# A change to a kernel

A Trainium2 kernel in raw Bass. Each change is traced through the code before it is run; then its result is given, and at the end why.

## The inputs

From the reference program:

~~~python
kernel_name = 'mk_adaln_d2_jaxref_r8_059e0f'
~~~

The reference program's inputs, by name, type and shape:

~~~text
L0_attn_x: float32 [1, 2048, 128]
L0_attn_norm_g: float32 [128]
L0_attn_norm_b: float32 [128]
L0_attn_qw: float32 [128, 128]
L0_attn_kw: float32 [128, 128]
L0_attn_vw: float32 [128, 128]
L0_attn_ow: float32 [128, 128]
L0_attn_ob: float32 [128]
L0_attn_ffn_norm_g: float32 [128]
L0_attn_ffn_norm_b: float32 [128]
L0_attn_w1: float32 [256, 128]
L0_attn_b1: float32 [256]
L0_attn_w2: float32 [128, 256]
L0_attn_b2: float32 [128]
L0_ffn_w_router: float32 [128, 8]
L0_ffn_w1: float32 [8, 128, 512]
L0_ffn_b1: float32 [8, 512]
L0_ffn_w2: float32 [8, 512, 128]
L0_ffn_b2: float32 [8, 128]
L0_c: float32 [1, 128]
L0_wmod: float32 [128, 768]
L1_attn_W_in: float32 [512, 128]
L1_attn_conv_w: float32 [256, 1, 4]
L1_attn_conv_b: float32 [256]
L1_attn_A_log: float32 [256, 16]
L1_attn_W_dt: float32 [256, 64]
L1_attn_b_dt: float32 [256]
L1_attn_W_B: float32 [16, 128]
L1_attn_W_C: float32 [16, 128]
L1_attn_W_out: float32 [128, 256]
L1_ffn_w_freq_real: float32 [128, 128]
L1_ffn_w_freq_imag: float32 [128, 128]
L1_ffn_bias: float32 [128]
L1_c: float32 [1, 128]
L1_wmod: float32 [128, 768]
~~~

## The kernel

This version passes the check below. Parts that the changes do not touch are left out, as marked.

~~~python
from contextlib import ExitStack
import numpy as np
import concourse.bass as bass
from concourse import mybir
ALU = mybir.AluOpType
ACT = mybir.ActivationFunctionType
AX = mybir.AxisListType
F32 = mybir.dt.float32
F32R = mybir.dt.float32r
BF16 = mybir.dt.bfloat16
P = 128
T = 2048
D = 128
TC = 512
NC = T // TC
NJ = TC // P
HEADS = 16
DH = D // HEADS
E = 8
HID = 512
NK = HID // P
NG = 6
NS = 16
DI = 256
ND = DI // P
TAPS = 4
RANK = 64
EPS = 1e-5
NP = NS // 2
NR = DH // 2
NCB = 4
AHEAD = 12
HALO = TAPS - 1
# ... lines 34 to 39 stand in the diff
def build(nc, a, out):
    ctx = ExitStack()
    with ctx:
        def sb(name, shape, dt=F32):
            return ctx.enter_context(nc.sbuf_tensor(name, shape, dt))
        def ps(name):
            return ctx.enter_context(nc.psum_tensor(name, [P, TC], F32))
        def sem(name):
            return ctx.enter_context(nc.semaphore(name))
        cols = sb("cols", [P, len(COLS)])
        ident = sb("ident", [P, P])
# ... lines 51 to 59 left out
        w_cx = sb("w_cx", [P, ND, TAPS, P])
        w_dt = sb("w_dt", [P, ND, P])
        w_bc = sb("w_bc", [P, 96])
        w_out = sb("w_out", [P, ND, P])
        a_neg = sb("a_neg", [P, ND, NS])
# ... lines 65 to 68 left out
        mhalf = sb("mhalf", [P, NJ])
        X = sb("X", [P, NC * NJ, D])
        ln_st = sb("ln_st", [P, NJ, 6])
        ln_mv = sb("ln_mv", [P, NJ, 2])
        ln_ve = sb("ln_ve", [P, NJ])
        ln_rs = sb("ln_rs", [P, NJ])
        ln_x = sb("ln_x", [P, NJ, D])
        wts = sb("wts", [P, NL, P])
# ... lines 77 to 114 left out
        S = sbe("S", [P, DH, TC])
# ... lines 116 to 126 left out
        h2h = sb("h2h", [P, NL, TC], F32R)
        h2l = sb("h2l", [P, NL, TC], F32R)
# ... lines 129 to 136 left out
        dA = sb("dA", [P, 2 * 2 * ND, TC])
        Hs = sb("Hs", [P, 2 * ND, TC])
        Zev = sb("Zev", [P, 2 * ND, TC])
        ZS = sb("ZS", [P, 2 * ND, TC])
        Crow = sb("Crow", [P, 2 * NCB, TC])
        BCf = sb("BCf", [96, 2, TC])
        y2 = sb("y2", [P, ND, TC])
        cmp_ = y2[:, 1, :].rearrange("p (k t i j) -> p k t i j", k=2, t=NJ, i=E)
        gz = sb("gz", [P, 2 * ND, TC])
        xc = sb("xc", [P, ND, TC])
        dt = sb("dt", [P, 2 * ND, TC])
        u = sb("u", [P, 2 * ND, TC])
        P1 = y2[0:96, 0, 0:TC // 2].bitcast(BF16)
        ST = sb("ST", [96, 2, TC], BF16)
        HL = sb("HL", [P, ND, NS])
        Acc = sb("Acc", [P, 2, 2 * ND, TC])
        outb = h2T[:, :].rearrange("p (j d) -> p j d", j=NJ)
        pO, pY0, pY1, pB = (ps(n) for n in ("pO", "pY0", "pY1", "pB"))
# ... lines 155 to 158 left out
        pY = [pY0, pY1]
        PS = pH + pY
# ... lines 161 to 163 left out
            return ap.rearrange("p (j d) -> p j d", j=NJ)
        def half_of(t, c):
            return t[:, ND * (c % 2):ND * (c % 2) + ND, 0:WIDTHS[c]]
        def blocks(c):
            return WIDTHS[c] // P
        def rows_of(t, c):
            first = sum(WIDTHS[:c]) // P
            return t[:, first:first + blocks(c), :]
# ... lines 172 to 189 stand in the diff
            silu_c_ready mod_mm set_cb set_dve set_pool w_hi h2_hi h2_lo fr_mm fr_sb fft_mm fft_w exp_A neg_A
            ln_stats ln_rstd ln_xn ln_tr ln_evac conv_w
            gn_m gn_mm gn_v gn_r gn_ready xn_ready
            att_pick att_qkv att_sq att_hi att_lo att_ss att_nr att_r att_rb att_rbs att_vp
            att_kb att_qb att_qs att_u att_sc att_zo att_zs att_ow att_x2
            ffn_h ffn_silu ffn_o ffn_x3 ffn_tok ffn_x1
            moe_rt moe_lg moe_ex moe_w moe_wt moe_wts moe_bias moe_xb moe_h moe_g moe_g2 moe_acc
            mam_hist mam_xp mam_zp mam_gz mam_dtp mam_bc mam_bcs mam_xc mam_dt mam_u
            mam_st mam_cd mam_bB mam_ub mam_dA mam_sc mam_z mam_zs  mam_y mam_y2 mam_o mam_x
# ... lines 199 to 202 left out
        mam_s = [sem(f"mam_s{i}") for i in range(2)]
        NSM, NAT, NFF, NMO, NMA = 6, 2, 2, 5, 10
        c_rows = nc.dram_tensor("c_rows", (NL, NS, TC), F32).ap()
        block = ctx.enter_context(nc.Block())
        def later_stages():
            def inner(p):
                c, k = divmod(p, NP)
                tail, front = c - 1, c + 1
                plan = []
                if 0 <= tail:
                    plan += [(1, "mid", "gate", tail), (2, "A", "project", tail), (2, "end", "tail_x", tail),
                             (2, "end", "ln_stats", tail), (3, "C", "ln_turn", tail, 2),
                             (3, "end", "bias", tail), (4, "B", "fft", tail)]
                if 0 <= front < NL:
                    plan += [(4, "mid", "ln_stats", front), (5, "U", "ln_turn", front, 1),
                             (5, "A", "x_part", front, 0), (5, "B", "rows", front), (6, "A", "x_part", front, 1),
                             (6, "B", "dt_part", front, 0), (6, "C", "dt_part", front, 1), (7, "mid", "step", front)]
                if c >= 0:
                    plan += [(1, "A", "z_part", c, 0), (1, "B", "z_part", c, 1)]
                for q in range(1, NL):
                    at = k - (p + AHEAD - 3 * (q - 1))
                    plan += [(at, "mid", "ln_stats", q), (at + 1, "A", "ln_turn", q, 0),
                             (at + 1, "B", "route", q), (at + 2, "A", "turn", q), (at + 2, "B", "weigh", q)]
                return [stage for when, *stage in plan if when == k]
            yield (-AHEAD - 1, [("B", "route", 0)])
            first = {-AHEAD: [("C", "turn", 0)], 1 - AHEAD: [("A", "weigh", 0)]}
            for p in range(-AHEAD, NL * NP):
# ... lines 230 to 237 stand in the diff
        @block.sync
        def _(sp):
            sp.dma_start(cols[:, :], a["cols"]).then_inc(s["ld_small"], 16)
            xv = a["x"].rearrange("(c j p) d -> c p j d", c=NC, j=NJ)
            for c in range(NC):
                sp.dma_start(X[:, c * NJ:(c + 1) * NJ, :], xv[c]).then_inc(ld_x[c], 16)
                if c == 0:
                    sp.dma_start(ident[:, :], a["ident"]).then_inc(s["ld_small"], 16)
# ... lines 246 to 254 left out
            for n, t in (("w_in", w_in), ("w_dt", w_dt), ("w_bc", w_bc), ("w_out", w_out), ("a_log", a_neg),
                         ("w_freq", w_freq), ("conv_row", w_cx), ("part_row", part_row), ("later", later), ("dft", dft)):
                src = a[n].to_broadcast([P, ND, TAPS, P]) if n == "conv_row" else a[n]
                sp.dma_start(t[:], src).then_inc(s["ld_mam"], 16)
            ov = out.rearrange("(b p) d -> p b d", p=P)
            def store(c):
                sp.wait_ge(s["fft_x"], c + 1)
                sp.dma_start(rows_of(ov, c), outb[:, 0:blocks(c), :]).then_inc(s["out_done"], 16)
            for c in range(NL):
                w = WIDTHS[c]
# ... lines 265 to 267 left out
                for k in range(NP):
                    p = NP * c + k
                    if p >= NCB:
                        sp.wait_ge(s["mam_z"], 2 * (p - NCB + 1))
                    rows = c_rows[c:c + 1, 2 * k:2 * k + 2, 0:w].to_broadcast([P, 2, w])
                    q = p % NCB
                    sp.dma_start(Crow[:, 2 * q:2 * q + 2, 0:w], rows).then_inc(mam_c[q], 16)
                if c:
                    store(c - 1)
            store(NL - 1)
            sp.wait_ge(s["out_done"], 16 * NL)
        @block.gpsimd
        def _(pool):
            chain = [0]
            def link(ins):
                ins.then_inc(s["pool_chain"], 1)
# ... lines 284 to 294 stand in the diff
                                             ALU.subtract, ALU.mult)
                ins.then_inc(s["ln_xn"], 1)
                L[0] += 1
            def gn(g):
                pool.wait_ge(s["gn_v"], g + 1)
                pool.tensor_tensor(gn_rs[:, :], gn_ve[:, :], mhalf[:, 0:1], ALU.pow).then_inc(s["gn_r"], 1)
            done = {"mam_z": 0, "mam_zs": 0}
            def output(p, o):
# ... lines 303 to 309 stand in the diff
                    Z = Acc[:, c % 2, part, 0:w]
                    if c >= 2:
                        pool.wait_ge(s["mam_y2"], 2 * (c - 1))
                else:
                    Z = [Zev, ZS][p % 2][:, part, 0:w]
                    if p >= 2 and o == 0 and sums(p - 2):
                        pool.wait_ge(mam_s[p % 2], 16 * sums(p - 2))
                if o == 0:
                    pool.wait_ge(mam_c[p % NCB], 16 * (p // NCB + 1))
                pool.wait_ge(s["mam_sc"], 2 * m + 2)
                pool.tensor_tensor(Z, Hs[:, 2 * o:2 * o + 2, 0:w],
                                   Crow[:, 2 * (p % NCB) + o:2 * (p % NCB) + o + 1, 0:w].to_broadcast([P, ND, w]),
                                   ALU.mult).then_inc(s["mam_z"], 1)
                done["mam_z"] = m + 1
            def add_up(p):
                c, k = divmod(p, NP)
                if alone(p) or k == 0:
                    return
                w = WIDTHS[c]
                pool.wait_ge(s["mam_z"], 2 * p + 2)
                if sums(p - 1):
                    pool.wait_ge(mam_s[(p - 1) % 2], 16 * sums(p - 1))
                pool.dma_start(Acc[:, c % 2, :, 0:w], [Zev, ZS][p % 2][:, :, 0:w], accum_op=ALU.add).then_inc(mam_s[p % 2], 16)
            link(pool.memset(mhalf[:, :], -0.5))
            pool.memset(ones[:, :], 1.0).then_inc(s["set_pool"], 1)
            for c in range(NC):
                jj = slice(c * NJ, (c + 1) * NJ)
                pool.wait_ge(s["ln_stats"], c + 1)
                link(pool.tensor_scalar(ln0_ve[:, jj], ln0_mv[:, jj, 1], EPS, None, ALU.add))
                pool.tensor_tensor(ln0_rs[:, jj], ln0_ve[:, jj], mhalf[:, :], ALU.pow).then_inc(s["ln_rstd"], 1)
            L[0] = NC
            gn(0)
            def expert_weights(q):
# ... lines 343 to 347 left out
                pool.tensor_tensor(w_e2[:, part, :], w_e2[:, part, :], gb.to_broadcast([P, E * NK // NC, P]),
                                   ALU.mult).then_inc(s["set_pool"], 1)
                part = slice(E // NC * q, E // NC * (q + 1))
                pool.wait_ge(s["w_hi"], q + 1)
                pool.tensor_tensor(w_e1l[:, part, :], w_e1[:, part, :], w_e1h[:, part, :].bitcast(F32),
                                   ALU.subtract).then_inc(s["set_pool"], 1)
                if q == 0:
                    pool.tensor_tensor(b_e2[:, :, :], b_e2[:, :, :], gb.to_broadcast([P, NJ, P]),
                                       ALU.mult).then_inc(s["set_pool"], 1)
            pool.wait_ge(s["ld_mam"], 16 * NMA)
            pool.tensor_copy(sel[:, :], part_row[:, :]).then_inc(s["set_pool"], 1)
            for d in range(ND):
                pool.tensor_tensor(w_cx[:, d, :, :], w_cx[:, d, :, :], w_in[:, d:d + 1, :].to_broadcast([P, TAPS, P]),
                                   ALU.mult).then_inc(s["conv_w"], 1)
            for c in range(NC):
                for r in range(NR):
# ... lines 364 to 368 left out
                    pool.tensor_tensor(ZA[:, :, :], Qsb[:, 2 * (R % 2):2 * (R % 2) + 2, :], S[:, 2 * r:2 * r + 2, :],
                                       ALU.mult).then_inc(s["att_zo"], 1)
# ... lines 371 to 380 left out
            pool.tensor_tensor(w_out[:, :, :], w_out[:, :, :], gates[:, 2:3, :].to_broadcast([P, ND, P]),
                               ALU.mult).then_inc(s["set_pool"], 1)
            ln(0)
            def bias(c):
# ... lines 385 to 387 left out
                J = blocks(c)
                pool.tensor_tensor(outb[:, 0:J, :], rows_of(X, c), bias_row[:, None, :].to_broadcast([P, J, D]),
                                   ALU.add).then_inc(s["fft_b"], 1)
            def route(c):
                w = WIDTHS[c]
                pool.wait_ge(s["h2_hi"], c + 1)
                pool.wait_ge(s["ln_evac"], E0[c])
                pool.tensor_tensor(h2l[:, c, 0:w], h2T[:, 0:w], h2h[:, c, 0:w].bitcast(F32),
                                   ALU.subtract).then_inc(s["h2_lo"], 1)
                done["h2_lo"] = c + 1
            def rows(c):
                w = WIDTHS[c]
                st, bc = ST[:, c % 2, 0:w], BCf[:, c % 2, 0:w]
                pool.wait_ge(s["mam_bcs"], c + 1)
                pool.wait_ge(s["ln_xn"], L[0])
# ... lines 403 to 405 left out
                link(pool.tensor_copy(st, bc))
                link(pool.tensor_tensor(st[32:64, :], bc[32:64, :], st[32:64, :], ALU.subtract))
                link(pool.tensor_tensor(P1[64:96, 0:w], bc[64:96, :], st[64:96, :], ALU.subtract))
                link(pool.tensor_tensor(bc[64:96, :], bc[64:96, :], st[64:96, :], ALU.subtract))
                pool.tensor_tensor(st[64:96, :], bc[64:96, :], P1[64:96, 0:w], ALU.subtract).then_inc(s["mam_st"], 1)
                pool.wait_ge(s["mam_st"], c + 1)
            def gate(c):
                if not summed(c):
                    return
                w, p = WIDTHS[c], NP * (c + 1) - 1
                pool.wait_ge(mam_s[p % 2], 16 * sums(p))
                pool.wait_ge(s["mam_gz"], ND * (c + 1))
                if c:
                    pool.wait_ge(s["mam_o"], c)
                pool.tensor_tensor(Acc[:, c % 2, 0:2, 0:w], Acc[:, c % 2, 0:2, 0:w], Acc[:, c % 2, 2:4, 0:w],
                                   ALU.add).then_inc(s["mam_zs"], 1)
                pool.wait_ge(s["mam_zs"], c + 1)
                done["mam_zs"] = c + 1
                for d in range(ND):
                    pool.tensor_tensor(y2[:, d, 0:w], Acc[:, c % 2, d, 0:w], half_of(gz, c)[:, d, :],
                                       ALU.mult).then_inc(s["mam_y2"], 1)
# ... lines 427 to 434 stand in the diff
                run(stages, False)
                if 0 <= p < NL * NP:
                    output(p, 1)
                    add_up(p)
                run(stages, True)
        @block.vector
        def _(vec):
            chain = [0]
            L = [0]
            def link(ins):
                ins.then_inc(s["vec_chain"], 1)
                chain[0] += 1
                vec.wait_ge(s["vec_chain"], chain[0])
            def sig(ins, name, count):
                ins.then_inc(s[name], 1)
                vec.wait_ge(s[name], count)
            def ln_stats(c):
                Xc = rows_of(X, c)
                vec.wait_ge(s["ln_xn"], L[0])
                L[0] += 1
                for j in range(blocks(c)):
                    ins = vec.bn_stats(ln_st[:, j, :], Xc[:, j, :])
                link(ins)
# ... lines 458 to 463 stand in the diff
                vec.scalar_tensor_tensor(gn_me[:, 1:2], gn_mv[:, 0:1], gn_mv[:, 0:1], gn_mv[:, 1:2],
                                         ALU.mult, ALU.add).then_inc(s["gn_m"], 1)
                vec.wait_ge(s["gn_mm"], g + 1)
                link(vec.tensor_copy(gn_g[:, :], pO[:, 0:2]))
                link(vec.scalar_tensor_tensor(gn_ve[:, :], gn_g[:, 0:1], gn_g[:, 0:1], gn_g[:, 1:2],
                                              ALU.mult, ALU.subtract))
                vec.tensor_scalar(gn_ve[:, :], gn_ve[:, :], -1.0, EPS, ALU.mult, ALU.add).then_inc(s["gn_v"], 1)
                vec.wait_ge(s["gn_r"], g + 1)
                link(vec.tensor_tensor(gn_sb[:, 0:1], gn_rs[:, :], col(gamma), ALU.mult))
                link(vec.scalar_tensor_tensor(gn_sb[:, 1:2], gn_g[:, 0:1], gn_sb[:, 0:1], col(beta),
                                              ALU.mult, ALU.subtract))
                vec.tensor_scalar(gn_sb[:, 1:2], gn_sb[:, 1:2], -1.0, None, ALU.mult).then_inc(s["gn_ready"], 1)
            def ln0_stats(c):
                vec.wait_ge(ld_x[c], 16)
                for j in range(c * NJ, (c + 1) * NJ):
                    ins = vec.bn_stats(ln0_st[:, j, :], X[:, j, :])
                link(ins)
                for j in range(c * NJ, (c + 1) * NJ):
                    ins = vec.bn_aggr(ln0_mv[:, j, :], ln0_st[:, j, :])
                ins.then_inc(s["ln_stats"], 1)
            def modulation(l):
                vec.wait_ge(s["mod_mm"], 2 * l + 2)
                vec.tensor_copy(mods[:, 4 * l:4 * l + 4], [pT, pB][l][:, 0:4])
                link(vec.tensor_copy(gates[:, 2 * l:2 * l + 2, :], [pO, pY0][l][:, 0:256].rearrange("p (g d) -> p g d", g=2)))
                mc = mods[:, 4 * l:4 * l + 4].rearrange("p (a b) -> p a b", b=2)[:, :, 1]
                vec.tensor_scalar(mc, mc, 1.0, None, ALU.add).then_inc(s["set_dve"], 1)
            def clamp_gates():
                link(vec.tensor_scalar(gate_t[:, :, :], gates[:, :, :], 0.0, 2.0, ALU.is_ge, ALU.mult))
                link(vec.scalar_tensor_tensor(gates[:, :, :], gates[:, :, :], -1.0, gates[:, :, :], ALU.mult, ALU.max))
                link(vec.tensor_scalar(gates[:, :, :], gates[:, :, :], 0.25, None, ALU.max))
                link(vec.scalar_tensor_tensor(gates[:, :, :], gate_t[:, :, :], -1.0, gates[:, :, :], ALU.add, ALU.mult))
                vec.tensor_tensor(diag_ga[:, :], ident[:, :], gates[:, 0, :], ALU.mult)
                vec.tensor_tensor(bias_row[:, :], bias_row[:, :], gates[:, 3, :], ALU.mult).then_inc(s["set_dve"], 1)
# ... lines 497 to 503 left out
            for c in range(NC):
                vec.wait_ge(s["ln_rstd"], c + 1)
                vec.wait_ge(s["ln_stats"], c + 1)
                for j in range(c * NJ, (c + 1) * NJ):
                    ins = vec.tensor_scalar(ln0_x[:, j, :], X[:, j, :], ln0_mv[:, j, 0:1], ln0_rs[:, j:j + 1],
                                            ALU.subtract, ALU.mult)
                ins.then_inc(s["ln_xn"], 1)
            L[0] = NC
# ... lines 512 to 515 left out
            link(ins)
            gn(0, "norm_g", "norm_b")
            def qk_parts(c):
                for k in range(2):
                    vec.wait_ge(s["att_hi"], 2 * c + k + 1)
                    vec.wait_ge(s["att_sq"], 2 * c + k + 1)
                    vec.tensor_tensor(qk_lo[:, 2 * (c % 2) + k, :], pY[k][:, :], qk_hi[:, 2 * (c % 2) + k, :].bitcast(F32),
                                      ALU.subtract).then_inc(s["att_lo"], 1)
            def norms(c):
                vec.wait_ge(s["att_nr"], c + 1)
                link(vec.tensor_scalar(nrm[:, :], nrm[:, :], 1e-12, None, ALU.max))
                vec.reciprocal(rnm[:, :], nrm[:, :]).then_inc(s["att_r"], 1)
            def values(c):
                vec.wait_ge(s["att_qkv"], 3 * c + 3)
                vec.wait_ge(s["att_rbs"], 2 * c + 2)
                sig(vec.tensor_tensor(vp[:, :], pB[:, :], rb[:, 2 * (c % 2) + 1, :], ALU.mult), "att_vp", c + 1)
            def finish(c):
                vec.wait_ge(s["att_ow"], NR * (c + 1))
                link(vec.scalar_tensor_tensor(pO[:, :], pO[:, :], float(1.0 / np.sqrt(DH)), rb[:, 2 * (c % 2), :],
                                              ALU.mult, ALU.mult))
                sig(vec.scalar_tensor_tensor(hT[:, c, :], pO[:, :], col("ob"), hT[:, c, :], ALU.add, ALU.add),
                    "att_x2", c + 1)
                link(vec.bn_stats(gn_st[:, c, :], hT[:, c, :]))
            vec.memset(wts[:, :, :], 0.0)
            vec.tensor_copy(pick[:, :, :].rearrange("p i (h v) -> p i h v", v=DH),
                            ident[:, :].rearrange("p (h i) -> p i h", i=DH)[:, :, :, None].to_broadcast([P, DH, HEADS, DH])
# ... lines 542 to 546 left out
            for c in range(NC):
                for r in range(NR):
# ... lines 549 to 551 left out
                    for o in range(2):
                        i = 2 * r + o
                        vec.wait_ge(s["att_kb"], 2 * R + o + 1)
                        sig(vec.tensor_tensor(pH[o][:, :], pH[o][:, :], vp[:, :], ALU.mult), "att_u", 2 * R + o + 1)
                        sig(vec.tensor_tensor_scan(S[:, i, :], col("gamma").to_broadcast([P, TC]), pH[o][:, :],
                                                   S[:, i, TC - 1:TC] if c else 0.0, ALU.mult, ALU.add),
# ... lines 558 to 570 left out
            vec.scalar_tensor_tensor(w_fft[:, :], pH0[:, 0:P], 1.0 / D, gates[:, 3, :], ALU.mult, ALU.mult).then_inc(s["fft_w"], 1)
            vec.wait_ge(s["exp_A"], 1)
            vec.tensor_scalar(a_neg[:, :, :], a_neg[:, :, :], -1.0, None, ALU.mult).then_inc(s["neg_A"], 1)
            def ffn_x1(c):
                vec.wait_ge(s["ffn_tok"], c + 1)
                Xc = X[:, c * NJ:(c + 1) * NJ, :]
                sig(vec.tensor_tensor(Xc, Xc, j4([pB, pC][c % 2][:, :]), ALU.add), "ffn_x1", c + 1)
            for c in range(NC):
# ... lines 579 to 581 left out
                vec.scalar_tensor_tensor(x3T[:, c % 2, :], pY[c % 2][:, :], col("b2"), hT[:, c, :], ALU.add,
# ... lines 583 to 585 left out
                if c == 1:
                    ln_stats(0)
            ffn_x1(NC - 1)
            def route(c, b):
                J = blocks(c)
                vec.wait_ge(s["moe_rt"], c + 1)
                logits = PS[b][:, 0:J * E].rearrange("p (j e) -> p j e", j=J)
                mx, sm, rs = (s4[:, k, 0:J] for k in range(3))
                def over(v):
                    return v[:, :, None].to_broadcast([P, J, E])
                link(vec.tensor_reduce(mx, logits, AX.X, ALU.max))
                vec.tensor_tensor(lg[:, 0:J, :], logits, over(mx), ALU.subtract).then_inc(s["moe_lg"], 1)
                vec.wait_ge(s["moe_ex"], c + 1)
                link(vec.tensor_reduce(sm, ex[:, 0:J, :], AX.X, ALU.add))
                link(vec.reciprocal(rs, sm))
                link(vec.tensor_tensor(pr[:, 0:J, :], ex[:, 0:J, :], over(rs), ALU.mult))
                full = [P, J, E, E]
                G, M = cmp_[:, 0, 0:J, :, :], cmp_[:, 1, 0:J, :, :]
                link(vec.tensor_tensor(G, pr[:, 0:J, None, :].to_broadcast(full), pr[:, 0:J, :, None].to_broadcast(full), ALU.is_gt))
                link(vec.tensor_tensor(M, G, later[:, None, :, 0:E].to_broadcast(full), ALU.mult))
                link(vec.tensor_tensor(G, M, M.rearrange("p t i j -> p t j i"), ALU.subtract))
                link(vec.tensor_reduce(rank[:, 0:J, :], G, AX.X, ALU.add))
                link(vec.tensor_tensor(rank[:, 0:J, :], rank[:, 0:J, :], later[:, None, :, E].to_broadcast([P, J, E]), ALU.is_lt))
                sig(vec.tensor_tensor(wts[:, c, 0:J * E].rearrange("p (t e) -> p t e", e=E), rank[:, 0:J, :], pr[:, 0:J, :],
                                      ALU.mult), "moe_w", c + 1)
            def weigh(c, b):
                vec.wait_ge(s["moe_bias"], c + 1)
                Xc = rows_of(X, c)
                sig(vec.tensor_tensor(Xc, Xc, tokens(PS[b], c), ALU.add), "moe_xb", c + 1)
            def moe_acc(g):
                c, e = divmod(g, E)
                vec.wait_ge(s["moe_g2"], NK * (g + 1))
                for j in range(blocks(c)):
                    Xj = rows_of(X, c)[:, j, :]
                    ins = vec.scalar_tensor_tensor(Xj, pO[:, j * P:(j + 1) * P], wts[:, c, j * E + e:j * E + e + 1], Xj,
                                                   ALU.mult, ALU.add)
                sig(ins, "moe_acc", g + 1)
            def step(c):
# ... lines 624 to 626 left out
                sig(vec.tensor_tensor(half_of(u, c), d_, xc[:, :, 0:WIDTHS[c]], ALU.mult), "mam_u", c + 1)
            def products(m):
                p, o = divmod(m, 2)
                c, w = p // NP, WIDTHS[p // NP]
                vec.wait_ge(s["mam_bB"], m + 1)
                vec.tensor_tensor(pU[:, :, 0:w], half_of(u, c), pB[:, None, 0:w].to_broadcast([P, ND, w]),
                                  ALU.mult).then_inc(s["mam_ub"], 1)
            def scans(m):
                p, o = divmod(m, 2)
                c, k = divmod(p, NP)
                n, w = 2 * k + o, WIDTHS[c]
                vec.wait_ge(s["mam_ub"], m + 1)
                vec.wait_ge(s["mam_dA"], ND * (m + 1))
                if m >= 2:
                    vec.wait_ge(s["mam_z"], m - 1)
                for d in range(ND):
                    vec.tensor_tensor_scan(Hs[:, 2 * o + d, 0:w], dA[:, 4 * (p % 2) + 2 * o + d, 0:w], pU[:, d, 0:w],
                                           HL[:, d, n:n + 1] if c else 0.0, ALU.mult, ALU.add).then_inc(s["mam_sc"], 1)
                vec.wait_ge(s["mam_sc"], 2 * m + 2)
                if c + 1 < NL:
                    vec.tensor_reduce(HL[:, :, n], Hs[:, 2 * o:2 * o + 2, w - 1:w], AX.X, ALU.max)
            def gate(c):
                if summed(c):
                    return
                vec.wait_ge(s["mam_y"], totals(NP * (c + 1) - 1))
                for d in range(ND):
                    vec.tensor_tensor(y2[:, d, 0:WIDTHS[c]], pY[d][:, 0:WIDTHS[c]], half_of(gz, c)[:, d, :], ALU.mult).then_inc(s["mam_y2"], 1)
            def tail_x(c):
                vec.wait_ge(s["mam_o"], c + 1)
                Xc = rows_of(X, c)
                sig(vec.tensor_tensor(Xc, Xc, tokens(PS[tail_bank(c)], c), ALU.add), "mam_x", c + 1)
            def fft(c, b):
                vec.wait_ge(s["fft_b"], c + 1)
                vec.wait_ge(s["fft_o"], c + 1)
                ob = outb[:, 0:blocks(c), :]
                sig(vec.tensor_tensor(ob, tokens(PS[b], c), ob, ALU.add), "fft_x", c + 1)
            vec.memset(h3T[:, 0:HALO], 0.0).then_inc(s["mam_hist"], 1)
            def run(p, stages, last):
                for at, stage, c, *k in stages:
# ... lines 666 to 673 stand in the diff
                g = p + AHEAD
                scan = 0 <= p < NL * NP
                if scan:
                    products(2 * p)
                    scans(2 * p)
                if 0 < g <= NL * E:
                    moe_acc(g - 1)
                run(p, stages, False)
# ... lines 682 to 684 left out
                run(p, stages, True)
        @block.scalar
        def _(act):
            chain = [0]
            L = [0]
            def link(ins):
                ins.then_inc(s["act_chain"], 1)
                chain[0] += 1
                act.wait_ge(s["act_chain"], chain[0])
# ... lines 694 to 699 left out
            def ln(dest, c, m, b, high=None):
                act.wait_ge(s["ln_tr"], L[0] + 1)
                w = WIDTHS[c]
                if high is not None:
                    act.wait_ge(s["h2_lo"], c)
                    act.wait_ge(s["moe_rt"], c)
                    nc.scalar.activation(high, PS[b][:, 0:w], ACT.Identity, bias=mods[:, m:m + 1],
                                         scale=mods[:, m + 1:m + 2]).then_inc(s["h2_hi"], 1)
                nc.scalar.activation(dest, PS[b][:, 0:w], ACT.Identity, bias=mods[:, m:m + 1],
                                     scale=mods[:, m + 1:m + 2]).then_inc(s["ln_evac"], 1)
                L[0] += 1
            act.wait_ge(s["set_dve"], 1)
            for c in range(NC):
                act.wait_ge(s["ln_tr"], c + 1)
                nc.scalar.activation(hT[:, c, :], pCT[:, c % 2, :], ACT.Identity, bias=mods[:, 0:1],
                                     scale=mods[:, 1:2]).then_inc(s["ln_evac"], 1)
            L[0] = NC
            def xn_of(k, c):
# ... lines 718 to 720 left out
                nc.scalar.activation(xn[:, c % 2, :], hT[:, c, :], ACT.Identity, bias=gn_sb[:, 1:2],
                                     scale=gn_sb[:, 0:1]).then_inc(s["xn_ready"], 1)
            def qk_parts(c):
                for k in range(2):
# ... lines 725 to 727 left out
                    nc.scalar.copy(qk_hi[:, 2 * (c % 2) + k, :], pY[k][:, :]).then_inc(s["att_hi"], 1)
                    nc.scalar.activation(q2[:, k, :], pY[k][:, :], ACT.Square).then_inc(s["att_sq"], 1)
# ... lines 730 to 732 left out
            def spread(c):
                for k in range(2):
# ... lines 735 to 737 left out
                    nc.scalar.copy(rb[:, 2 * (c % 2) + k, :], pY[k][:, :]).then_inc(s["att_rbs"], 1)
# ... lines 739 to 762 left out
            for c in range(NC):
                if c + 1 < NC:
                    xn_of(1, c + 1)
                for m in range(2):
# ... lines 767 to 769 left out
                    nc.scalar.activation(h1[:, 2 * (c % 2) + m, :], pH[m][:, :], ACT.Silu,
                                         bias=col(f"b1_{m}")).then_inc(s["ffn_silu"], 1)
                if c == 3:
                    ln(h2T[:, 0:WIDTHS[0]], 0, 2, 1, h2h[:, 0, 0:WIDTHS[0]])
            def route(c, b):
                act.wait_ge(s["moe_lg"], c + 1)
                nc.scalar.activation(ex[:, 0:blocks(c), :], lg[:, 0:blocks(c), :], ACT.Exp).then_inc(s["moe_ex"], 1)
# ... lines 777 to 779 left out
            def x_part(c, d, b):
                w = WIDTHS[c]
# ... lines 782 to 784 left out
                nc.scalar.activation(xc[:, d, 0:w], PS[b][:, 0:w], ACT.Silu, bias=col(f"conv_b{d}")).then_inc(s["mam_xc"], 1)
                if d and c + 1 < NL:
                    nc.scalar.copy(h3T[:, 0:HALO], h3T[:, w:w + HALO]).then_inc(s["mam_hist"], 1)
            def rows(c, b):
                w = WIDTHS[c]
# ... lines 790 to 793 left out
            def dt_part(c, d, b):
# ... lines 795 to 798 left out
                nc.scalar.activation(v_[:, d, :], PS[b][:, 0:WIDTHS[c]], ACT.Softplus,
                                     bias=col(f"b_dt{d}")).then_inc(s["mam_dt"], 1)
            def z_part(c, d, b):
                act.wait_ge(s["mam_zp"], 2 * c + d + 1)
                nc.scalar.activation(half_of(gz, c)[:, d, :], PS[b][:, 0:WIDTHS[c]], ACT.Silu).then_inc(s["mam_gz"], 1)
            def hidden(g, ks):
                for k in ks:
                    n = NK * g + k
                    e, w = g % E, WIDTHS[g // E]
# ... lines 808 to 810 left out
                    nc.scalar.activation(gel[:, n % NG, 0:w], pH[n % 2][:, 0:w], ACT.Gelu_apprx_tanh,
                                         bias=b_e1[:, NK * e + k:NK * e + k + 1]).then_inc(s["moe_g"], 1)
# ... lines 813 to 842 left out
        def _(pe):
            mm = nc.tensor.matmul
            L = [0]
            held = {}
            def use(bank, free, count):
                if bank in held:
                    pe.wait_ge(s[held[bank][0]], held[bank][1])
                held[bank] = (free, count)
            def ln(c, b):
                use(b, "ln_evac", L[0] + 1)
                pe.wait_ge(s["ln_xn"], L[0] + 1)
                for j in range(blocks(c)):
                    ins = nc.tensor.transpose(PS[b][:, j * P:(j + 1) * P], ln_x[:, j, :], ident[:, :])
                ins.then_inc(s["ln_tr"], 1)
                L[0] += 1
            def gn(g):
                pe.wait_ge(s["gn_m"], g + 1)
                mm(pO[:, 0:2], group_avg[:, :], gn_me[:, :], start=True, stop=True).then_inc(s["gn_mm"], 1)
# ... lines 861 to 870 left out
            for c in range(NC):
# ... lines 872 to 875 left out
                pe.wait_ge(s["ln_xn"], c + 1)
                for j in range(NJ):
                    ins = nc.tensor.transpose(pCT[:, c % 2, j * P:(j + 1) * P], ln0_x[:, c * NJ + j, :], ident[:, :])
                ins.then_inc(s["ln_tr"], 1)
            L[0] = NC
            def warm(bank, n):
                for _ in range(n):
                    mm(bank[:, :], ident[:, :], X[:, 0:NJ, :], start=True, stop=True)
# ... lines 884 to 890 left out
            def qkv(c):
# ... lines 892 to 894 left out
                for k in range(2):
                    mm(pY[k][:, :], w_qkv[:, k, :], xn[:, c % 2, :], start=True, stop=True).then_inc(s["att_qkv"], 1)
            def v_part(c):
                if c:
                    pe.wait_ge(s["att_vp"], c)
                mm(pB[:, :], w_qkv[:, 2, :], xn[:, c % 2, :], start=True, stop=True).then_inc(s["att_qkv"], 1)
            def norms(c):
# ... lines 902 to 904 left out
                for k in range(2):
                    for j in range(NJ):
                        ins = mm(pY1[:, k * NJ + j:k * NJ + j + 1], q2[:, k, j * P:(j + 1) * P], ones[:, 0:1],
                                 start=True, stop=True)
                ins.then_inc(s["att_ss"], 1)
            def spread(c):
                pe.wait_ge(s["att_r"], c + 1)
                for k in range(2):
                    for j in range(NJ):
                        r = rnm[:, k * NJ + j:k * NJ + j + 1].to_broadcast([P, P])
                        ins = mm(pY[k][:, j * P:(j + 1) * P], r, ident[:, :], start=True, stop=True)
                    ins.then_inc(s["att_rb"], 1)
            def replicate(bank, c, k, i):
                mm(bank, pick[:, i, :], qk_hi[:, 2 * (c % 2) + k, :], start=True, stop=False)
                return mm(bank, pick[:, i, :], qk_lo[:, 2 * (c % 2) + k, :], start=False, stop=True)
            def out_part(R):
# ... lines 921 to 924 left out
                mm(pO[:, :], w_o[:, :], ZAs[:, R % 2, :], start=(r == 0), stop=(r == NR - 1)).then_inc(s["att_ow"], 1)
# ... lines 926 to 934 left out
            for stage in (qkv, norms, spread):
                stage(0)
# ... lines 937 to 953 left out
            for k in range(2):
                mm(pH[k][:, 0:P], w_freq[:, k, :], dft[:, 0, :], start=True, stop=False)
                mm(pH[k][:, 0:P], w_freq[:, 1 - k, :], dft[:, 1 + k, :], start=False, stop=True).then_inc(s["fr_mm"], 1)
            out_part(NR * NC - 2)
            pe.wait_ge(s["fr_sb"], 2)
            mm(pH0[:, 0:P], g_freq[:, 0, :], dft[:, 0, :], start=True, stop=False)
            mm(pH0[:, 0:P], g_freq[:, 1, :], dft[:, 2, :], start=False, stop=True).then_inc(s["fft_mm"], 1)
            out_part(NR * NC - 1)
            warm(pB, 3)
            gn(1)
            warm(pB, 3)
            pe.wait_ge(s["ld_ffn"], 16 * NFF)
            def ffn_tok(c):
# ... lines 967 to 969 left out
                for j in range(NJ):
                    ins = mm([pB, pC][c % 2][:, j * P:(j + 1) * P], x3T[:, c % 2, j * P:(j + 1) * P], diag_ga[:, :],
                             start=True, stop=True)
                ins.then_inc(s["ffn_tok"], 1)
            for c in range(NC):
                pe.wait_ge(s["xn_ready"], NC + c + 1)
                for m in range(2):
# ... lines 977 to 980 left out
                    mm(pH[m][:, :], w_f1[:, m, :], xn[:, c % 2, :], start=True, stop=True).then_inc(s["ffn_h"], 1)
                if c:
                    ffn_tok(c - 1)
                for m in range(2):
# ... lines 985 to 987 left out
                    ins = mm(pY[c % 2][:, :], w_f2[:, m, :], h1[:, 2 * (c % 2) + m, :], start=(m == 0), stop=(m == 1))
                ins.then_inc(s["ffn_o"], 1)
            ln(0, 1)
            ffn_tok(NC - 1)
            def route(c, b):
# ... lines 993 to 997 left out
                for j in range(blocks(c)):
                    ins = mm(PS[b][:, j * E:(j + 1) * E], h[:, j * P:(j + 1) * P], w_router[:, :], start=True, stop=True)
                ins.then_inc(s["moe_rt"], 1)
            def turn(c, b):
                pe.wait_ge(s["moe_w"], c + 1)
                use(b, "moe_wts", c + 1)
                nc.tensor.transpose(PS[b][:, P:2 * P], wts[:, c, :], ident[:, :]).then_inc(s["moe_wt"], 1)
            def weigh(c, b):
                pe.wait_ge(s["moe_wts"], c + 1)
                use(b, "moe_xb", c + 1)
                for j in range(blocks(c)):
                    ins = mm(PS[b][:, j * P:(j + 1) * P], wT[:, :], b_e2[:, j, :], start=True, stop=True)
                ins.then_inc(s["moe_bias"], 1)
            def up(g, k):
                n = NK * g + k
                use(n % 2, "moe_g", n + 1)
                c, part, w = g // E, slice(k * P, (k + 1) * P), WIDTHS[g // E]
# ... lines 1015 to 1018 left out
                mm(pH[n % 2][:, 0:w], w_e1h[:, g % E, part], h2h[:, c, 0:w], start=True, stop=False)
                mm(pH[n % 2][:, 0:w], w_e1h[:, g % E, part], h2l[:, c, 0:w], start=False, stop=False)
                mm(pH[n % 2][:, 0:w], w_e1l[:, g % E, part], h2h[:, c, 0:w], start=False, stop=True).then_inc(s["moe_h"], 1)
            def down(g, k):
# ... lines 1023 to 1026 left out
                J = blocks(g // E)
                for j in range(J):
                    ins = mm(pO[:, j * P:(j + 1) * P], gel[:, n % NG, j * P:(j + 1) * P], w_e2[:, NK * (g % E) + k, :],
                             start=(k == 0 and j == 0), stop=(k == NK - 1 and j == J - 1), skip_group_check=True)
                ins.then_inc(s["moe_g2"], 1)
            def pair(p, stages):
                g = p + AHEAD
                moe = 0 <= g < NL * E
# ... lines 1035 to 1037 left out
                if any(at == "U" for at, *_ in stages) and not moe:
                    run(p, stages, "U")
                if 0 <= p < NL * NP:
                    row_b(2 * p + 1)
                if moe:
                    run(p, stages, "U")
                if moe:
                    up(g, 2)
                    up(g, 3)
# ... lines 1047 to 1057 stand in the diff
                if not early and 0 <= 2 * p + 2 < NL * NS:
                    row_b(2 * p + 2)
                run(p, stages, "B")
                if moe:
                    down(g, 2)
                    down(g, 3)
                run(p, stages, "C")
            def x_part(c, d, b):
                w = WIDTHS[c]
                pe.wait_ge(s["ln_evac"], E1[c])
                pe.wait_ge(s["mam_hist"], c + 1)
                if c == 0:
                    pe.wait_ge(s["conv_w"], ND)
                use(b, "mam_xc", 2 * c + d + 1)
                for k in range(TAPS):
                    ins = mm(PS[b][:, 0:w], w_cx[:, d, k, :], h3T[:, k:k + w], start=(k == 0), stop=(k == TAPS - 1))
                ins.then_inc(s["mam_xp"], 1)
            def rows(c, b):
                pe.wait_ge(s["ln_evac"], E1[c])
                use(b, "mam_bcs", c + 1)
                mm(PS[b][0:96, 0:WIDTHS[c]], w_bc[:, :], h4T[:, 0:WIDTHS[c]], start=True, stop=True).then_inc(s["mam_bc"], 1)
            def dt_part(c, d, b):
                pe.wait_ge(s["ln_evac"], E1[c])
                use(b, "mam_dt", 2 * c + d + 1)
                mm(PS[b][:, 0:WIDTHS[c]], w_dt[:, d, :], h4T[:, 0:WIDTHS[c]], start=True, stop=True).then_inc(s["mam_dtp"], 1)
            def z_part(c, d, b):
                use(b, "mam_gz", 2 * c + d + 1)
                mm(PS[b][:, 0:WIDTHS[c]], w_in[:, ND + d, :], h4T[:, 0:WIDTHS[c]], start=True, stop=True).then_inc(s["mam_zp"], 1)
            def row_b(m):
                c, n = divmod(m, NS)
                w = WIDTHS[c]
                if n == 0:
                    pe.wait_ge(s["mam_st"], c + 1)
# ... lines 1091 to 1120 stand in the diff
                    pe.wait_ge(s["set_pool"], 4 + 2 * NC)
                use(b, "mam_x", c + 1)
                for j in range(blocks(c)):
                    for d in range(ND):
                        ins = mm(PS[b][:, j * P:(j + 1) * P], y2[:, d, j * P:(j + 1) * P], w_out[:, d, :],
                                 start=(d == 0), stop=(d == 1))
                ins.then_inc(s["mam_o"], 1)
            def fft(c, b):
                use(b, "fft_x", c + 1)
                pe.wait_ge(s["ln_evac"], E2[c])
                for j in range(blocks(c)):
# ... lines 1132 to 1138 stand in the diff
                        mine[stage](*k, stage_bank(p, at))
            for p, stages in later_stages():
                pair(p, stages)
def constants():
    n = np.arange(D)
    turn = 2 * np.pi * (np.outer(n, n) % D) / D
    dft = np.stack([np.cos(turn), np.sin(turn), -np.sin(turn)], 1).astype(np.float32)
    group = (n[:, None] // DH == n[None, :] // DH).astype(np.float32) / DH
# ... lines 1147 to 1151 left out
    return {"dft": dft, "group_avg": group, "later": later, "part_row": part_row,
            "ident": np.eye(P, dtype=np.float32), "gamma": np.repeat(gam.astype(np.float32), DH)}
def kernel(**inputs):
# ... lines 1155 to 1160 left out
    def rows(w, n):
# ... lines 1162 to 1171 left out
    conv = v["L1_attn_conv_w"][:, 0, :].reshape(ND, P, TAPS).transpose(0, 2, 1)
# ... lines 1173 to 1178 left out
    arrays = {
        "x": v["L0_attn_x"][0], "cols": np.stack([cols[n] for n in COLS], 1), "ident": k["ident"],
        "group_avg": k["group_avg"], "dft": k["dft"], "later": k["later"], "part_row": k["part_row"],
        "w_qkv": np.stack([qT, kT, vT], 1), "w_o": v["L0_attn_ow"].T,
        "w_f1": tiles(v["L0_attn_w1"].T, 2), "w_f2": rows(v["L0_attn_w2"].T, 2),
# ... lines 1184 to 1187 left out
        "w_in": tiles(v["L1_attn_W_in"].T, 4), "w_dt": tiles(w_dt, ND),
        "w_bc": np.concatenate([bc, bc, bc], 1), "w_out": rows(v["L1_attn_W_out"].T, ND),
        "a_log": rows(v["L1_attn_A_log"], ND),
# ... lines 1191 to 1202 left out
~~~

## The check

Each version is built for the chip and then run in the instruction-level simulator with its race detector on. The run must end, and the outputs must be finite and agree with the reference within bounds. A version can fail by a data race, a semaphore race, a deadlock, NaN or inf, wrong values, a read of memory that it has not written, or a refusal by the build. The simulator fills memory that was never written with NaN and refuses most reads of bytes that still belong to an earlier tile. The race detector takes semaphore waits and drains, with what follows from them, as order. Queue order serves between TensorE's matmuls and transposes, except in the row-tile case below; on another engine it does not order a compute instruction's write after an earlier compute instruction's read, whatever the distance. It also counts as data races, when nothing orders them, two engines on one PSUM bank and 32-partition quadrant, reads included; two matmuls from different row tiles of one tiling mode into one bank and quadrant; and two Pool instructions in which different Q7 cores both read or both write the same 16 partitions, the cores being counted from each operand's start partition. A wait on an engine's compute instruction covers its earlier compute instructions. Most reads of SBUF or PSUM bytes last written under another tensor's name are refused, padding included.

## Change 1, to the kernel above

~~~diff
--- before.py
+++ after.py
@@ -34,6 +34,7 @@
 WIDTHS = [512, 512, 512, 512]
 NL = len(WIDTHS)
 ALONE = (NL * E - AHEAD) // 2 * 2
+TOT = (ALONE + NP - 1) // NP * NP
 COLS = ["norm_g", "norm_b", "ob", "ffn_g", "ffn_b", "b1_0", "b1_1", "b2", "conv_b0", "conv_b1",
         "b_dt0", "b_dt1", "c0", "c1", "gamma"]
 COL = {n: i for i, n in enumerate(COLS)}
@@ -172,18 +173,18 @@
         def tokens(bank, c):
             return bank[:, 0:WIDTHS[c]].rearrange("p (j d) -> p j d", d=P)
         def alone(p):
-            return p >= ALONE
+            return p >= TOT
         def stage_bank(p, at):
             return (2 if p < ALONE else 0) + int(at in ("B", "U"))
         def tail_bank(c):
             return [(stage_bank(p, at)) for p, stages in later_stages() for at, stage, q, *_ in stages
                     if stage == "project" and q == c][0]
         def totals(p):
-            return p + 1 - ALONE
+            return p + 1 - TOT
         def summed(c):
-            return NP * (c + 1) <= ALONE
+            return NP * (c + 1) <= TOT
         def sums(p):
-            return len([q for q in range(min(p + 1, ALONE)) if q % 2 == p % 2 and q % NP])
+            return len([q for q in range(min(p + 1, TOT)) if q % 2 == p % 2 and q % NP])
         def col(n):
             return cols[:, COL[n]:COL[n] + 1]
         names = """ld_small ld_attn ld_ffn ld_moe ld_mam
@@ -230,8 +231,8 @@
                 yield (p, first.get(p, []) + inner(p))
             last = NL - 1
             for stage in (("A", "total", NL * NP - 1), ("end", "gate", last), ("A", "project", last), ("end", "tail_x", last),
-                          ("end", "bias", last), ("mid", "ln_stats", last),
-                          ("A", "ln_turn", last, 2), ("A", "fft", last)):
+                          ("end", "bias", last), ("mid", "ln_last", last), ("A", "fill", 4),
+                          ("A", "ln_turn", last, 2), ("A", "fill", 1), ("A", "fft", last)):
                 yield (NL * NP, [stage])
         turns = [(0, 0)] + [(k[0], c) for _, stages in later_stages() for at, stage, c, *k in stages if stage == "ln_turn"]
         E0, E1, E2 = ({c: NC + i + 1 for i, (which, c) in enumerate(turns) if which == n} for n in range(3))
@@ -284,11 +285,15 @@
                 chain[0] += 1
                 pool.wait_ge(s["pool_chain"], chain[0])
             L = [0]
-            def ln(c):
+            def ln(c, last=False):
                 J = blocks(c)
                 pool.wait_ge(s["ln_stats"], L[0] + 1)
                 link(pool.tensor_scalar(ln_ve[:, 0:J], ln_mv[:, 0:J, 1], EPS, None, ALU.add))
-                link(pool.tensor_tensor(ln_rs[:, 0:J], ln_ve[:, 0:J], mhalf[:, 0:J], ALU.pow))
+                power = pool.tensor_tensor(ln_rs[:, 0:J], ln_ve[:, 0:J], mhalf[:, 0:J], ALU.pow)
+                if last:
+                    power.then_inc(s["ln_rstd"], 1)
+                    return
+                link(power)
                 pool.wait_ge(s["ln_tr"], L[0])
                 for j in range(J):
                     ins = pool.tensor_scalar(ln_x[:, j, :], rows_of(X, c)[:, j, :], ln_mv[:, j, 0:1], ln_rs[:, j:j + 1],
@@ -303,7 +308,7 @@
                 m, w = 2 * p + o, WIDTHS[p // NP]
                 c, k = divmod(p, NP)
                 part = slice(2 * o, 2 * o + 2)
-                if p >= ALONE + 2:
+                if p >= TOT + 2:
                     Z = [Zev, ZS][p % 2][:, part, 0:w]
                     pool.wait_ge(s["mam_y"], totals(p - 2))
                 elif k == 0 and not alone(p):
@@ -427,8 +432,8 @@
                 done["mam_y2"] = ND * (c + 1)
             def run(stages, last):
                 for at, stage, c, *k in stages:
-                    if (at in ("B", "C", "end")) == last and stage in ("ln_stats", "rows", "route", "gate", "bias"):
-                        {"ln_stats": ln, "rows": rows, "route": route, "gate": gate, "bias": bias}[stage](c)
+                    if (at in ("B", "C", "end")) == last and stage in ("ln_stats", "ln_last", "rows", "route", "gate", "bias"):
+                        {"ln_stats": ln, "ln_last": lambda c: ln(c, True), "rows": rows, "route": route, "gate": gate, "bias": bias}[stage](c)
             for p, stages in later_stages():
                 if 0 <= p < NL * NP:
                     output(p, 0)
@@ -458,6 +463,14 @@
                 for j in range(blocks(c)):
                     ins = vec.bn_aggr(ln_mv[:, j, :], ln_st[:, j, :])
                 ins.then_inc(s["ln_stats"], 1)
+            def ln_last(c):
+                ln_stats(c)
+                vec.wait_ge(s["ln_rstd"], NC + 1)
+                vec.wait_ge(s["ln_tr"], L[0] - 1)
+                for j in range(blocks(c)):
+                    ins = vec.tensor_scalar(ln_x[:, j, :], rows_of(X, c)[:, j, :], ln_mv[:, j, 0:1], ln_rs[:, j:j + 1],
+                                            ALU.subtract, ALU.mult)
+                ins.then_inc(s["ln_xn"], 1)
             def gn(g, gamma, beta):
                 link(vec.bn_aggr(gn_mv[:, :], gn_st[:, :, :].rearrange("p c k -> p (c k)")))
                 vec.tensor_copy(gn_me[:, 0:1], gn_mv[:, 0:1])
@@ -666,8 +679,8 @@
                     b = stage_bank(p, at)
                     if (at in ("B", "end")) != last:
                         continue
-                    if stage in ("ln_stats", "step", "gate", "tail_x"):
-                        {"ln_stats": ln_stats, "step": step, "gate": gate, "tail_x": tail_x}[stage](c)
+                    if stage in ("ln_stats", "ln_last", "step", "gate", "tail_x"):
+                        {"ln_stats": ln_stats, "ln_last": ln_last, "step": step, "gate": gate, "tail_x": tail_x}[stage](c)
                     elif stage in ("route", "weigh", "fft"):
                         {"route": route, "weigh": weigh, "fft": fft}[stage](c, b)
             for p, stages in later_stages():
@@ -1047,11 +1060,18 @@
                 early = not moe or any(at == "A" and stage in mine for at, stage, *_ in stages)
                 if moe and early and 0 <= 2 * p + 2 < NL * NS:
                     row_b(2 * p + 2)
+                free = ALONE <= p < TOT
+                if ALONE < p < NL * NP:
+                    total(p - 1, 0)
+                if free and not any(at == "A" and stage in mine for at, stage, *_ in stages):
+                    fill(2)
                 run(p, stages, "A")
                 if not moe and 0 <= 2 * p + 2 < NL * NS:
                     row_b(2 * p + 2)
-                if 0 < p < NL * NP:
-                    total(p - 1)
+                if ALONE < p < NL * NP:
+                    total(p - 1, 1)
+                if free and not any(at in ("B", "C") and stage in mine for at, stage, *_ in stages):
+                    fill(2)
                 if moe:
                     down(g, 0)
                     down(g, 1)
@@ -1091,30 +1111,29 @@
                 if m:
                     pe.wait_ge(s["mam_ub"], m)
                 mm(pB[:, 0:w], sel[:, n:n + 1].to_broadcast([96, P]), ST[:, c % 2, 0:w], start=True, stop=True).then_inc(s["mam_bB"], 1)
-            def total(p, b=None):
-                if not alone(p):
+            def total(p, o):
+                if not 0 <= p < NL * NP or not alone(p):
                     return
                 c, k = divmod(p, NP)
-                if k == 0 and c:
+                w = WIDTHS[c]
+                if k == 0 and o == 0 and c:
                     pe.wait_ge(s["mam_y2"], 2 * c)
-                w = WIDTHS[c]
-                if p == ALONE:
+                if p == TOT and o == 0:
                     use(2, "mam_y", 1)
                     use(3, "mam_y", 1)
-                first = k == 0 or p == ALONE
                 Z = [Zev, ZS][p % 2]
-                for o in range(2):
-                    pe.wait_ge(s["mam_z"], 2 * p + o + 1)
-                    for d in range(ND):
-                        ins = mm(pY[d][:, 0:w], ident[:, :], Z[:, 2 * o + d, 0:w], start=(first and o == 0),
-                                 stop=(k == NP - 1 and o == 1))
-                if p == ALONE + 1 and k > 1:
-                    for q in (p - 3, p - 2):
-                        pe.wait_ge(mam_s[q % 2], 16 * sums(q))
-                    for d in range(ND):
-                        for o in range(2):
-                            ins = mm(pY[d][:, 0:w], ident[:, :], Acc[:, c % 2, 2 * o + d, 0:w], start=False, stop=False)
-                ins.then_inc(s["mam_y"], 1)
+                pe.wait_ge(s["mam_z"], 2 * p + o + 1)
+                for d in range(ND):
+                    ins = mm(pY[d][:, 0:w], ident[:, :], Z[:, 2 * o + d, 0:w], start=(k == 0 and o == 0),
+                             stop=(k == NP - 1 and o == 1))
+                if o:
+                    ins.then_inc(s["mam_y"], 1)
+            def fill(n):
+                pe.wait_ge(s[held[2][0]], held[2][1])
+                warm(pY0, n)
+            def totals_of(p, b):
+                total(p, 0)
+                total(p, 1)
             def project(c, b):
                 pe.wait_ge(s["mam_y2"], 2 * c + 2)
                 if c == 0:
@@ -1132,7 +1151,8 @@
                     ins = mm(PS[b][:, j * P:(j + 1) * P], h4T[:, j * P:(j + 1) * P], w_fft[:, :], start=True, stop=True)
                 ins.then_inc(s["fft_o"], 1)
             mine = {"ln_turn": lambda c, which, b: ln(c, b), "route": route, "turn": turn, "weigh": weigh, "x_part": x_part,
-                    "rows": rows, "dt_part": dt_part, "z_part": z_part, "total": total, "project": project, "fft": fft}
+                    "rows": rows, "dt_part": dt_part, "z_part": z_part, "total": totals_of, "project": project, "fft": fft,
+                    "fill": lambda n, b: fill(n)}
             def run(p, stages, places):
                 for at, stage, *k in stages:
                     if at in places and stage in mine:
~~~

### Trace

1. Hunks in diff order.
   - Adds `TOT`. `alone`, `totals`, `summed` and `sums` move from `ALONE` to `TOT`; `stage_bank` keeps `ALONE`.
   - The last chunk's list gets `ln_last` and two `fill` stages.
   - Pool `ln` gains `last`, which increments `ln_rstd` and returns.
   - Pool `output` tests `TOT + 2`; Pool `run` dispatches `ln_last`.
   - Vector gains `ln_last`, which writes `ln_x` and increments `ln_xn`.
   - PE `pair` splits `total` into two halves and calls `fill` into pY0 (bank 2).
   - `total(p, o)` loses the Acc merge. `fill` and `totals_of` are new.

2. Constants. ALONE = (32-12)//2*2 = 20 and TOT = 27//8*8 = 24. Chunk 2 (p 16..23) now goes wholly through Acc, and chunk 3 (p 24..31) through PSUM. `totals(31)` = 8, and `total` increments `mam_y` once per pair for p 24..31, so 8 increments meet `vec.wait_ge(s["mam_y"], totals(...))` in the last gate.

3. Is chunk 2 complete in Acc? `output(16, o)` has k = 0 and is not alone: it writes Acc[:, 0] after `mam_y2` >= 2, which is gate(0). `add_up(17..23)` each issue one DMA after waiting for the previous one. For odd q < 24 there are 12 adds, so `sums(23)` = 12. `gate(2)` waits `mam_s[1]` >= 192. The even DMA of p = 22 was already waited for before p = 23's was issued. Nothing of chunk 2 needs the deleted Acc matmuls.

4. Do Zev and ZS get reused safely at the switch? p = 24 takes the else branch and waits `mam_s[0]` for `sums(22)`: even q not a multiple of 8 are 2,4,6,10,12,14,18,20,22, so 9, or 144. p = 25 waits 192. p = 26 waits `mam_y` >= `totals(24)` = 1, which is `total(24,1)`, after all four matmuls reading Zev. Closed by `if o: ins.then_inc(s["mam_y"], 1)`.

5. `mam_y2` is now incremented by Pool for chunks 0..2 and by Vector for chunk 3. Can the increments mix? `total(24,0)` waits `mam_y2` >= 6, and Vector's gate(3) waits `mam_y` >= 8, which follows. The same chain orders Vector's y2 writes after Pool's. `project(2)` at p = 26 reads y2 on PE before the matmul giving `mam_y` = 8, so the write after that read is ordered too. Pool's gate(2) waits `mam_o` >= 2 before writing y2, so project(1) has finished.

6. Deadlock at p = 25? PE issues `row_b(51)`, then `total(24,0)`, which waits `mam_y2` >= 6 and `mam_z` >= 49, and only then z_part(3) and `row_b(52)`. Pool at p = 25 does `output(25,0)`, then gate(2) at "mid". `output(25,0)` needs `mam_sc` >= 102, i.e. scans(50). Vector needs `row_b(50)`, issued by PE at p = 24, and `mam_dA` >= 102. Gate(2) also needs `mam_gz` >= 6, from p = 17. None of the printed waits needs `row_b(52)`.
   One question remains: ACT might place its z_part(3) wait before the exponentials of m = 50. ACT's loop is left out (lines 813 to 842). `dA` has two pair slots (`4 * (p % 2)`), which allows exponentials one pair ahead, but the order is not printed. This stays an open risk and not a finding.

7. Later pairs. At p = 26..31, `total(p-1,0)` waits `mam_z` >= 2p-1, which is `output(p-1,0)`, whose row was issued before. `output(p,·)` waits for `total(p-2,1)`, issued in PE trip p-1. At p = 32 `totals_of(31)` finishes. No cycle appears.

8. PSUM start flags. `start=(k == 0 and o == 0)` per d clears pY0 and pY1 at p = 24. `use(2,…)` and `use(3,…)` run first, at `p == TOT and o == 0`, and wait for the previous holders. Stop falls at k = 7, o = 1. The two banks are separate, so neither group clears the other.

9. Which trips fill? p = 20 has only fft at B: one fill before A. p = 21 has x_part at A and rows at B: none. p = 22: none. p = 23 has only step: two fills. All stages for p >= 20 take banks 0 and 1 by `stage_bank`, so bank 2 was last held by `ln_turn(1,2)` at p = 19, place C. `fill` waits `s[held[2][0]], held[2][1]`, which is that `ln_evac` count. ACT's single read of the bank carries this increment. fft(1) in the same trip needs that evacuation too; the fill asks for it earlier, before `row_b(42)`. The printed chain to this evacuation uses rows already issued.

10. Does the fill read X safely? `warm` reads X[:, 0:4], chunk 0. Its last write is tail_x(0) at p = 10. PE's project(0) held bank 2 with ("mam_x", 1), and `ln_turn(0,2)` at p = 11, place C, waits on it through `use`. Chunk 0 gets no later write, and Vector's later writes go to other rows.

11. Last fills. At p = 32 held[2] = ("mam_y", 1), which alone would not cover Vector's gate(3) reads of pY0. But `project` comes earlier on PE and waits `mam_y2` >= 8, both gate instructions. So fill(4) and fill(1) have no concurrent reader. project, ln_turn and fft use bank 0.

12. `ln_last`. Counts: Vector's L is 15 before the last call, so `ln_stats` waits `ln_xn` >= 15, and L becomes 16. `vec.wait_ge(s["ln_tr"], L[0] - 1)` waits for 15 transposes before overwriting `ln_x`. `ln_rstd` had NC = 4 increments, and Pool adds the fifth, matching `NC + 1`. `ln_rs` and `ln_mv` are then ordered: Pool waited `ln_stats`, carried by the last `bn_aggr`, so Vector's read of its own `ln_mv` is covered by a semaphore path. The Trainium skill says on VectorE that the DRAIN after every op does not make a same-engine read of a fresh result safe; here a real wait stands between.

13. X chunk 3 for that read was written by tail_x with `sig`. Pool's pow overwrites `ln_rs` after `ln_stats`, which follows Vector's wait on the previous `ln_xn`, so earlier Pool reads are done. Vector's sixteenth `ln_xn` increment comes after waiting for 15, so the counts from two engines do not mix. PE then waits 16. The operands are SBUF tiles with [P,1] scalars, all legal on Vector.

14. Dispatch. "fill" unpacks as `("fill", 4)` and reaches `mine["fill"](4, bank)`. Vector and Pool ignore it. Vector and Pool both run `ln_last` at "mid". ACT's dispatcher is not printed.

15. Weighing. The riskiest new access is the fill into pY0 at the end, closed by `pe.wait_ge(s["mam_y2"], 2 * c + 2)` in `project`. The riskiest order is `total(24,0)` ahead of z_part, which leans on ACT's unprinted order. Nothing printed fails, so the forecast is a pass.

Verdict before the run: it passes the check (chance of passing: 85 in 100).

### Result

The version passed the check. It also gave the right result on a Trainium2 chip.

## Why change 1 passed

A near version failed with a data race:

~~~text
PsumBankConflict: PSUM bank conflict (core 0): DVE READ(pO) and the earlier PE WRITE(pO) both use PSUM bank 0, partitions 0-31, and nothing orders them: the earlier instruction is PE instruction #1370 and engine DVE is only synchronized with PE instructions through #1363.
Prior Instruction I-5001 :  PE Matmult out=[dt.float32@pO_set:[[512, 128], [1, 512]]] in=[dt.float32@X_set:[[2048, 128], [1, 512]], dt.float32@ident_set:[[128, 128], [1, 128]]] start_tensor_calc=True stop_tensor_calc=True tile_size=(128, 128) tile_position=(0, 0) 
[cut]
~~~

From that version to this one:

~~~diff
--- before.py
+++ after.py
@@ -1065,5 +1065,5 @@
                     total(p - 1, 0)
                 if free and not any(at == "A" and stage in mine for at, stage, *_ in stages):
-                    warm(pO, 2)
+                    fill(2)
                 run(p, stages, "A")
                 if not moe and 0 <= 2 * p + 2 < NL * NS:
@@ -1072,5 +1072,5 @@
                     total(p - 1, 1)
                 if free and not any(at in ("B", "C") and stage in mine for at, stage, *_ in stages):
-                    warm(pO, 2)
+                    fill(2)
                 if moe:
                     down(g, 0)
@@ -1129,4 +1129,7 @@
                 if o:
                     ins.then_inc(s["mam_y"], 1)
+            def fill(n):
+                pe.wait_ge(s[held[2][0]], held[2][1])
+                warm(pY0, n)
             def totals_of(p, b):
                 total(p, 0)
@@ -1150,5 +1153,5 @@
             mine = {"ln_turn": lambda c, which, b: ln(c, b), "route": route, "turn": turn, "weigh": weigh, "x_part": x_part,
                     "rows": rows, "dt_part": dt_part, "z_part": z_part, "total": totals_of, "project": project, "fft": fft,
-                    "fill": lambda n, b: warm(pO, n)}
+                    "fill": lambda n, b: fill(n)}
             def run(p, stages, places):
                 for at, stage, *k in stages:
~~~

The weak point is the warm-up matmuls that PE issues at p = 20. In that trip `moe` is false (g = 32), but Vector still runs `moe_acc(31)`, which reads pO after `vec.wait_ge(s["moe_g2"], NK * (g + 1))`. That wait covers PE only through the last `down` matmul. PE needs no `moe_acc` count before a fill.

The near version's `warm(pO, 2)` therefore wrote pO beside that read. The message names a matmul with `X_set` and `ident_set` operands as PE #1370, with DVE synchronized through #1363. The printed order fits: last `down` matmul, four transposes of `ln_turn(1,2)`, `row_b(41)`, two fills. The pair is likely `moe_acc(31)` and the second of those fills.

This version writes pY0 instead, after `pe.wait_ge(s[held[2][0]], held[2][1])`. At p = 20 the last printed holder of bank 2 is `ln_turn(1,2)` of p = 19, so PE waits for its `ln_evac`. Before the last fills, `project` has waited for `mam_y2` at 8, which covers Vector's pY0 reads.

The deciding rule is the message's: two engines on one bank and quadrant need an order. The Trainium skill's PSUM page gives the same rule and calls the collision a hardware error.

The trace in hindsight. The forecast was right. Steps 9 and 11 decided it: bank 2's holder at the first fills, and the `mam_y2` wait before the last ones. Recounted: TOT is 24, `sums(23)` is 12, `sums(22)` is 9, Vector's L is 15 before the last call, and `ln_rstd` needs 5. The pass settles step 6's doubt about ACT's order at p = 25 in the simulator, and the separate chip run gave the right result. Steps 6 and 14 name ACT code that is left out; step 9's "ACT's single read" rests on that code too. The trace did not ask why pO would be unsafe, which the near run shows.

To carry over. When dummy matmuls are added to keep TensorE busy, find the last engine that reads the chosen PSUM bank and check that PE waits for that read, including a reader that runs one trip after the last real matmul.
